# A change to a kernel

A Trainium2 kernel in raw Bass for eight cores. Each change is traced through the code before it is run; then its result is given, and at the end why.

## The inputs

From the reference program:

~~~python
kernel_name = 'mk_prb_d2_jaxref_1024_593dd6'
~~~

The reference program's inputs, by name, type and shape, before any split over the cores:

~~~text
L0_attn_x: float32 [8, 2048, 1024]
L0_attn_conv_w: float32 [1024, 1, 4]
L0_attn_conv_b: float32 [1024]
L0_attn_in_proj_w: float32 [320, 1024]
L0_attn_in_proj_b: float32 [320]
L0_attn_A_log: float32 [64]
L0_attn_out_proj_w: float32 [1024, 64]
L0_attn_out_proj_b: float32 [1024]
L0_ffn_gate_w: float32 [8, 1024]
L0_ffn_gate_bias: float32 [8]
L0_ffn_w1: float32 [8, 1024, 1024]
L0_ffn_w3: float32 [8, 1024, 1024]
L0_ffn_w2: float32 [8, 1024, 1024]
L0_ffn_sw1: float32 [2048, 1024]
L0_ffn_sw3: float32 [2048, 1024]
L0_ffn_sw2: float32 [1024, 2048]
L1_attn_Wq: float32 [1024, 1024]
L1_attn_Wk: float32 [1024, 1024]
L1_attn_Wv: float32 [1024, 1024]
L1_attn_Wo: float32 [1024, 1024]
L1_ffn_router_w: float32 [8, 1024]
L1_ffn_w1: float32 [8, 4096, 1024]
L1_ffn_b1: float32 [8, 4096]
L1_ffn_w2: float32 [8, 1024, 4096]
L1_ffn_b2: float32 [8, 1024]
~~~

## The kernel

This version passes the check below. Parts that the changes do not touch are left out, as marked.

~~~python
import numpy as np
import itertools
from contextlib import ExitStack
import concourse.bass as bass
import concourse.mybir as mybir
from concourse.bass_utils import run_bass_kernel_spmd
F32 = mybir.dt.float32
BF16 = mybir.dt.bfloat16
I32 = mybir.dt.int32
U32 = mybir.dt.uint32
AF = mybir.ActivationFunctionType
ALU = mybir.AluOpType
AX = mybir.AxisListType
D = 1024
T = 2048
# ... lines 16 to 21 left out
CW = 512
NCH = T // CW
NTT = T // 128
# ... lines 25 to 27 left out
NBLK = T // 64
NQ = NTT * NBLK
VG = 256
TS = 256
NTILE = 23
NFT = F1 // 128
NCK = 16
CKE = 128 * 4096
# ... lines 36 to 42 stand in the diff
PD = 3 * DS
class Sig:
    def __init__(self, h):
        self.h = h
# ... lines 47 to 57 left out
        for _ in g:
            raise AssertionError("a part has more steps than were counted")
def build():
    nc = bass.Bass("TRN2", target_bir_lowering=False)
    def ext(name, shape):
        return nc.dram_tensor(name, shape, F32, kind="ExternalInput").ap()
# ... lines 64 to 81 left out
    d_wo = ext("wo", [D, D])
    d_lw = [ext(f"l1w{i}", [NE * CKE]) for i in range(NCK)]
# ... lines 84 to 92 stand in the diff
            return ctx.enter_context(nc.sbuf_tensor(name, shape, dt))
        def ps(name, shape, dt, ctx):
            return ctx.enter_context(nc.psum_tensor(name, shape, dt))
        def sig(name):
            return Sig(top.enter_context(nc.semaphore(name)))
        xn = sb("xn", [128, KT * T], BF16)
# ... lines 99 to 101 left out
        rowi = sb("rowi", [128, 128], BF16)
        coli = sb("coli", [128, 128], BF16)
# ... lines 104 to 107 left out
        thr = sb("thr", [128, NE], F32)
# ... lines 109 to 114 stand in the diff
        negE = sb("negE", [128, NBLK * 64], BF16)
        eps_ln = sb("eps_ln", [128, 1], F32)
        qscale = sb("qscale", [128, 1], F32)
        def xnv(k, c):
            return xn[:, k * T + c * CW: k * T + (c + 1) * CW]
# ... lines 120 to 127 stand in the diff
                self.tef = sb(f"{name}_tef", [128, NTILE], F32)
                self.logits, self.exp_in, self.exp_out, self.chosen_ok, self.ranks, self.placed, self.gates = (
                    sig(f"{name}_{n}") for n in ("lg", "xi", "xo", "ch", "rk", "pl", "gk"))
# ... lines 131 to 199 left out
            def place(self, v, rk, only_new):
# ... lines 201 to 212 left out
                v.tensor_reduce(ap(self.nt8, 0, (1, NE), (1, 1)), ap(self.cmp8, 0, (NE, NE), (1, NE)),
                                axis=AX.X, op=ALU.add)
# ... lines 215 to 222 left out
                v.tensor_reduce(ap(self.tef, 0, (1, NTILE), (1, 1)), ap(self.cmpt, 0, (NE, NTILE), (1, NE)),
                                axis=AX.X, op=ALU.add)
# ... lines 225 to 233 left out
                if only_new:
                    v.memset(self.new[:, 0:1], 1.0)
                    v.tensor_tensor(self.new[:, 1:NTILE], self.tef[:, 1:NTILE], self.tef[:, 0:NTILE - 1], ALU.not_equal)
                    v.tensor_scalar(self.cmpt[:, 0:NTILE], self.tef[:], float(CKE), float(-NE * CKE), ALU.mult, ALU.add)
# ... lines 238 to 240 left out
                    v.tensor_scalar(self.te[:], self.cmpt[:, 0:NTILE], float(NE * CKE), None, ALU.add)
                else:
# ... lines 243 to 263 stand in the diff
        with nc.Block("init", no_gpsimd_drain=True) as blk, \
                nc.sbuf_tensor("blkx_tmp", [128, NBLK * 64], BF16) as blkx, \
                nc.sbuf_tensor("rmod_tmp", [128, 1], BF16) as rmod:
            @blk.sync
            def _(s):
                s.dma_start(out=gbias_tok[:], in_=d_gbias).then_inc(s_ldb.h, 16)
                s.dma_start(out=b1_sb[:], in_=d_b1).then_inc(s_b1.h, 16)
            @blk.gpsimd
            def _(g):
                g.iota(rowi[:, :], [[0, 128]], channel_multiplier=1,
                       allow_small_or_imprecise_dtypes=True)
                g.iota(coli[:, :], [[1, 128]], channel_multiplier=0,
                       allow_small_or_imprecise_dtypes=True)
                g.iota(blkx[:, :], [[1, NBLK], [0, 64]], channel_multiplier=0,
                       allow_small_or_imprecise_dtypes=True)
                g.drain().then_inc(s_iota.h, 1)
                for dst, src in [(gatew_b, d_gatew), (routerw_b, d_routerw)]:
                    g.dma_start(out=dst[:].rearrange("p (k m) -> p k m", k=KT),
                                in_=src.rearrange("(k p) m -> p k m", p=128)).then_inc(s_ldg.h, 16)
                g.dma_start(out=b2_sb[:], in_=d_b2).then_inc(s_ldg.h, 16)
            @blk.vector
            def _(v):
                v.memset(ones[:], 1.0)
                v.memset(eps_ln[:], EPS_LN)
                v.memset(qscale[:], 0.125)
                v.wait_ge(s_iota.h, 1)
                v.tensor_tensor(ustr[:], rowi[:], coli[:], ALU.is_lt)
                v.tensor_scalar(thr[:], coli[:, 0:NE], float(TS), 0.5, ALU.mult, ALU.add)
# ... lines 292 to 298 stand in the diff
                                blkx[:], ALU.is_equal)
                v.drain()
                v.tensor_scalar(negE[:], negE[:], -1.0, None, ALU.mult)
        s_ldw, s_wm, s_taps, s_cb, s_cbe, s_z, s_zero = (
            sig(n) for n in ("s_ldw", "s_wm", "s_taps", "s_cb", "s_cbe", "s_z", "s_zero"))
        x_ld = [sig(f"x_ld{i}") for i in range(3)]
        x_st = [sig(f"x_st{i}") for i in range(3)]
        ln_v, ln_s, ln_n, ln_t, ln_e = (sig(n) for n in ("ln_v", "ln_s", "ln_n", "ln_t", "ln_e"))
        ip_mm, ip_ev, ss_a, ss_v, ss_y = (sig(n) for n in ("ip_mm", "ip_ev", "ss_a", "ss_v", "ss_y"))
        sh_h, sh_s, sh_m, sd_mm, sd_ev = (sig(n) for n in ("sh_h", "sh_s", "sh_m", "sd_mm", "sd_ev"))
# ... lines 309 to 321 left out
        def stage_front():
            with ExitStack() as ctx, nc.Block("l0front", no_gpsimd_drain=True) as blk:
                r0.tables(ctx)
                hs = sb("hs", [128, 16 * D], BF16, ctx)
                sup = [sb(f"sup{i}", [128, 4096], BF16, ctx) for i in range(2)]
                taps = sb("taps", [128, DCONV * KT * PD], BF16, ctx)
                xt = [sb(f"xt{i}", [128, D], F32, ctx) for i in range(3)]
# ... lines 329 to 350 left out
                zsrc = hs[:, 12 * D:14 * D]
# ... lines 352 to 356 left out
                @blk.sync
                def _(s):
                    s.dma_start(out=inpw.rearrange("p (k m) -> p k m", k=KT),
                                in_=d_inpw.rearrange("(k p) m -> p k m", p=128)).then_inc(s_ldw.h, 16)
# ... lines 361 to 366 stand in the diff
                        s.dma_start(out=xt[tt % 3][:], in_=d_x[tt * 128:(tt + 1) * 128, :]).then_inc(x_ld[tt % 3].h, 16)
# ... lines 368 to 373 stand in the diff
                            n = NTT + i
                            if i >= 3:
                                s.wait_ge(x_st[n % 3].h, 16 * (i // 3))
                            s.dma_start(out=xt[n % 3][:], in_=d_x[i * 128:(i + 1) * 128, :]).then_inc(x_ld[n % 3].h, 16)
# ... lines 378 to 385 left out
                def _(g):
# ... lines 387 to 396 left out
                    g.wait_ge(r0.placed.h, 1)
                    for n in range(4):
                        for i in range(8):
                            r0.scatter(g, (n * 8 + i) // NTT, (n * 8 + i) % NTT)
                        chunk_in(g, 2 + n)
                    g.wait_ge(s_sc.h, 16 * 2 * NTT)
# ... lines 403 to 408 stand in the diff
                @blk.tensor
                def _(t):
# ... lines 411 to 432 left out
                    mm.then_inc(r0.logits.h, 1)
# ... lines 434 to 450 left out
                    t.wait_ge(r0.chosen_ok.h, 1)
                    t.wait_ge(s_cbe.h, 1)
                    t.matmul(P[3][:, 0:NC8], ustr[:], r0.chosen[:], start=True, stop=True)
                    t.matmul(P[3][:, NC8:2 * NC8], ones[:], r0.chosen[:], start=True, stop=True).then_inc(r0.ranks.h, 1)
                    for h in range(2):
# ... lines 456 to 470 left out
                        t.wait_ge(r0.placed.h, 1)
# ... lines 472 to 559 left out
                def _(s):
                    s.wait_ge(s_ldw.h, 16 * 5)
                    s.activation(asml[:, 0:1], alog[:], AF.Exp).then_inc(ss_a.h, 1)
                    for i in range(NTT + 1):
                        if i < NTT:
                            s.wait_ge(ln_v.h, i + 1)
                            s.activation(rs[i % 2][:], mv[i % 2][:, 1:2], AF.Sqrt, bias=eps_ln[:]).then_inc(ln_s.h, 1)
                        if i >= 1:
                            tt = i - 1
                            s.wait_ge(ln_t.h, tt + 1)
                            s.activation(xn[:].rearrange("p (k t) -> p k t", k=KT)[:, :, tt * 128:(tt + 1) * 128],
                                         P[tt % 2][:].bitcast(BF16).rearrange("p (k t) -> p k t", k=KT),
                                         AF.Copy).then_inc(ln_e.h, 1)
                    s.wait_ge(r0.exp_in.h, 1)
                    s.activation(r0.l[:], r0.l[:], AF.Exp).then_inc(r0.exp_out.h, 1)
                    for _ in weave(up_act(s, 0), 32, ssm_act(s), 4 * NCH):
                        pass
                    for _ in up_act(s, 1):
                        pass
                @blk.vector
                def _(v):
                    v.memset(zsrc, 0.0).then_inc(s_z.h, 1)
# ... lines 582 to 636 left out
                    for c in range(NCH):
                        for m, (dst, mw) in enumerate(((dc, 128), (bb, DS))):
                            n = 2 * c + m
                            v.wait_ge(ip_mm.h, n + 1)
                            v.tensor_scalar(dst[:, c * CW:(c + 1) * CW], P[4 + n % 4][0:mw, :], pb[0:mw, 2 + m:3 + m], None,
                                            ALU.add)
                            if c == NCH - 1:
                                v.drain()
                                v.tensor_copy(dst[:, T - 1:T], pb[0:mw, m:m + 1])
# ... lines 646 to 651 stand in the diff
                                pass
# ... lines 653 to 655 left out
                        for i in range(NTT // 2):
                            tt = h * (NTT // 2) + i
                            x = xt[(NTT + tt) % 3]
# ... lines 659 to 661 left out
                            for dh in range(2):
                                v.tensor_add(x[:, dh * CW:(dh + 1) * CW], x[:, dh * CW:(dh + 1) * CW], P[2 * (tt % 2) + dh][:])
                            v.drain().then_inc(sd_ev.h, 1)
        e_t, e_te, e_h, e_s, e_m, e_y, e_ye = (
# ... lines 666 to 672 stand in the diff
                xgr = [sb(f"e_xgr{i}", [128, 2 * D], BF16, ctx) for i in range(2)]
# ... lines 674 to 680 stand in the diff
                @blk.gpsimd
                def _(g):
                    def weights_in(i):
                        with g.register(f"l0_tile{i}") as r:
                            g.reg_load(r, r0.te[0:1, i:i + 1])
                            at = g.snap(r, donate=True, min_val=0, max_val=(NE - 1) * CKE)
                            for ck in range(NCK0):
                                if i and ck < 4:
                                    g.wait_ge(e_h.h, (i - 1) * NFT0 + 2 * (ck + 1))
                                elif i:
# ... lines 691 to 700 stand in the diff
                    def slots_in(i):
                        if i >= 2:
                            s.wait_ge(e_t.h, 2 * (i - 1))
                        s.dma_start(out=xgr[i % 2][:].rearrange("p (r d) -> p r d", r=2),
# ... lines 705 to 721 stand in the diff
                        t.wait_ge(e_x[i % 2].h, 16 * (i // 2 + 1))
                        for z in range(2):
                            if 2 * i + z:
                                t.wait_ge(e_te.h, 2 * i + z)
                            for k4 in range(4):
                                for sh in range(2):
                                    mm = t.transpose(TB[:, k4 * TS + sh * 128: k4 * TS + (sh + 1) * 128],
# ... lines 729 to 732 left out
                    for i in range(NTILE):
# ... lines 734 to 747 left out
                        for dh in range(2):
                            t.wait_ge(e_l[4 + dh].h, 16 * (i + 1))
                            if i:
                                t.wait_ge(e_ye.h, (i - 1) * 4 + 2 * dh + 2)
# ... lines 752 to 759 left out
                def _(s):
                    for n in range(NTILE * NFT0):
                        s.wait_ge(e_h.h, n + 1)
                        if n >= 2:
                            s.wait_ge(e_m.h, n - 1)
                        s.activation(sil[n % 2][:], H[n % 3][:, 0:TS], AF.Silu).then_inc(e_s.h, 1)
                @blk.vector
                def _(v):
                    def turn(i):
                        for z in range(2):
# ... lines 770 to 775 stand in the diff
                            v.wait_ge(e_s.h, n + 1)
                            v.wait_ge(e_h.h, n + 1)
                            v.tensor_mul(hT[:, ft * TS:(ft + 1) * TS], sil[n % 2][:], H[n % 3][:, TS:2 * TS]).then_inc(e_m.h, 1)
                        if i + 1 < NTILE:
                            turn(i + 1)
# ... lines 781 to 793 stand in the diff
        aw_k = [sig(f"aw_k{i}") for i in range(2)]
        def stage_mid(wv_s, wq_s, wk_s):
# ... lines 796 to 802 stand in the diff
                TB = [ps(f"m_tb{i}", [128, D], BF16, ctx) for i in range(2)]
                LG = ps("m_lg", [128, NC8], F32, ctx)
# ... lines 805 to 832 stand in the diff
                                in_=d_wq[:, 0:128].rearrange("(k p) m -> p k m", p=128)).then_inc(aw_q[0].h, 16)
                    g.dma_start(out=wk_s[0][:].rearrange("p (k m) -> p k m", k=KT),
                                in_=d_wk[:, 0:128].rearrange("(k p) m -> p k m", p=128)).then_inc(aw_k[0].h, 16)
                @blk.tensor
                def _(t):
                    for i in range(NTT + 1):
                        if i < NTT:
                            t.wait_ge(md_n.h, i + 1)
# ... lines 841 to 852 left out
                    mm.then_inc(r1.logits.h, 1)
                    t.wait_ge(r1.chosen_ok.h, 1)
                    t.matmul(RK[:, 0:NC8], ustr[:], r1.chosen[:], start=True, stop=True)
                    t.matmul(RK[:, NC8:2 * NC8], ones[:], r1.chosen[:], start=True, stop=True).then_inc(r1.ranks.h, 1)
                    t.wait_ge(r1.gates.h, 1)
# ... lines 858 to 863 left out
                def _(s):
                    xn3 = xn[:].rearrange("p (k t) -> p k t", k=KT)
                    for i in range(NTT + 1):
                        if i < NTT:
                            s.wait_ge(md_v.h, i + 1)
                            s.activation(rs[i % 2][:], mv[i % 2][:, 1:2], AF.Sqrt, bias=eps_ln[:]).then_inc(md_s.h, 1)
                        if i >= 1:
                            tt = i - 1
                            s.wait_ge(md_t.h, tt + 1)
                            s.activation(xn3[:, :, tt * 128:(tt + 1) * 128],
                                         TB[tt % 2][:].rearrange("p (k t) -> p k t", k=KT), AF.Copy).then_inc(md_e.h, 1)
                    s.wait_ge(r1.exp_in.h, 1)
                    s.activation(r1.g[:, NTT:2 * NTT], r1.g[:, NTT:2 * NTT], AF.Exp).then_inc(r1.exp_out.h, 1)
                    for h in range(2):
                        s.wait_ge(md_gt.h, h + 1)
                        s.activation(gt[:, h * D:(h + 1) * D], TB[h][0:NE, :], AF.Copy).then_inc(md_gte.h, 1)
                @blk.vector
                def _(v):
                    for i in range(NTT + 1):
# ... lines 883 to 893 stand in the diff
                            v.bn_aggr(mv[i % 2][:], st[:].rearrange("p (c s) -> p c s", s=6))
                            v.drain().then_inc(md_v.h, 1)
                        if i >= 1:
# ... lines 897 to 902 left out
                            v.drain().then_inc(md_n.h, 1)
# ... lines 904 to 906 left out
        qk_mm, qk_ev, vp_mm, vp_ev, st_mm, st_es, st_sg, bt_v, bt_s, bt_tr, bt_cp = (
            sig(n) for n in ("qk_mm", "qk_ev", "vp_mm", "vp_ev", "st_mm", "st_es", "st_sg", "bt_v", "bt_s",
                             "bt_tr", "bt_cp"))
        at_s, at_p, at_o, at_oc = (sig(n) for n in ("at_s", "at_p", "at_o", "at_oc"))
        o_st = [sig(f"o_st{i}") for i in range(NCH)]
        o_ld = sig("o_ld")
        f_x, f_t, f_te, f_h, f_g, f_w, f_ye = (
            sig(n) for n in ("f_x", "f_t", "f_te", "f_h", "f_g", "f_w", "f_ye"))
# ... lines 915 to 921 stand in the diff
            first = {}
# ... lines 923 to 939 left out
            n_up, n_tr, n_dn = [], [0], []
# ... lines 941 to 962 left out
            with ExitStack() as ctx, nc.Block("layer1", no_gpsimd_drain=True) as blk:
                o_pair = sb("o_pair", [128, T], BF16, ctx)
                pt_e = [sb(f"pt_e{i}", [128, CW], BF16, ctx) for i in range(3)]
                pt_o = [sb(f"pt_o{i}", [128, CW], BF16, ctx) for i in range(3)]
                es = [sb(f"es{i}", [128, CW], F32, ctx) for i in range(NES)]
                mu = [sb(f"mu{i}", [128, NQ], F32, ctx) for i in range(2)]
                sg = [sb(f"sg{i}", [128, NQ], F32, ctx) for i in range(2)]
# ... lines 970 to 983 stand in the diff
                NU = NTT * NCH
# ... lines 985 to 1066 left out
                def prep_act(s, u):
                    bank = itertools.count(first[u])
                    def stats(par, j0, j1):
                        for j in range(j0, j1):
                            e_ = (u * 2 + par) * NU + j
                            s.wait_ge(st_mm.h, e_ + 1)
                            if e_ >= NES:
                                s.wait_ge(st_sg.h, e_ - NES + 1)
                            s.activation(es[e_ % NES][:], PB[next(bank) % 2][:], AF.Exp).then_inc(st_es.h, 1)
# ... lines 1076 to 1079 left out
                    def turn_sums(z):
# ... lines 1081 to 1083 left out
                        for c in range(NCH):
                            s.wait_ge(bt_tr.h, z * NCH + c + 1)
                            s.activation(btr2[uz % 2][r:r + NBLK, c * CW:(c + 1) * CW], PB[next(bank) % 2][0:NBLK, :],
                                         AF.Copy).then_inc(bt_cp.h, 1)
# ... lines 1088 to 1094 left out
                    if u % 2 == 0:
                        if u >= 4:
                            s.wait_ge(at_o.h, (u - 2) * NCH * NTT)
                        for tt in range(NTT):
                            s.wait_ge(vp_mm.h, (u // 2) * NTT + tt + 1)
                            s.activation(v_t[(u // 2) % 2][:, tt * VG:(tt + 1) * VG], PB[next(bank) % 2][:, 0:VG],
                                         AF.Copy).then_inc(vp_ev.h, 1)
# ... lines 1102 to 1105 left out
                    for c in range(NCH):
                        if u and c == NCH - 1:
                            logs(2 * u - 1)
                        for z, dst in enumerate((q2[u % 2], k2[u % 2])):
                            s.wait_ge(qk_mm.h, u * 2 * NCH + c * 2 + z + 1)
                            if z == 0:
                                s.activation(dst[:, c * CW:(c + 1) * CW], PB[next(bank) % 2][:], AF.Copy,
                                             scale=qscale[:]).then_inc(qk_ev.h, 1)
                            else:
                                s.activation(dst[:, c * CW:(c + 1) * CW], PB[next(bank) % 2][:],
                                             AF.Copy).then_inc(qk_ev.h, 1)
# ... lines 1117 to 1126 left out
                def prep_dve(v, u):
                    def stats(par, j0, j1):
                        z = u * 2 + par
                        for j in range(j0, j1):
# ... lines 1131 to 1134 left out
                            v.tensor_reduce(bass.AP(sg[par], j * 8, [[NQ, 128], [1, 8], [1, 1]]), src,
                                            axis=AX.X, op=ALU.add).then_inc(st_sg.h, 1)
# ... lines 1137 to 1214 left out
                def out_act(s, u):
                    for qc in range(NCH):
# ... lines 1217 to 1225 left out
                        if u == NPAIR - 1:
                            s.activation(xn[:, u * T + qc * CW: u * T + (qc + 1) * CW], OB[:], AF.Copy).then_inc(at_oc.h, 1)
                        else:
                            if u:
                                s.wait_ge(o_st[qc].h, 16 * u)
                            s.activation(o_pair[:, qc * CW:(qc + 1) * CW], OB[:], AF.Copy).then_inc(at_oc.h, 1)
# ... lines 1232 to 1320 left out
                def ffn_act(s):
                    yield
                    s.wait_ge(f_b.h, 1)
                    for i in range(NTILE):
                        for m in range(16):
                            n = n_up[i] + m
                            s.wait_ge(f_h.h, i * 16 + m + 1)
                            for f2 in range(2):
                                ft = 2 * m + f2
                                a = s.activation(hT[:, ft * TS:(ft + 1) * TS], FB[n % 3][:, f2 * TS:(f2 + 1) * TS], AF.Gelu,
# ... lines 1331 to 1334 left out
                        for dh in range(2):
                            for fg in range(4):
# ... lines 1337 to 1347 stand in the diff
                        for z in range(2):
                            n = n_tr[i] + z
                            v.wait_ge(f_t.h, 2 * i + z + 1)
                            v.tensor_copy(xgT[:, z * 4 * TS:(z + 1) * 4 * TS], FB[n % 3][:].bitcast(BF16)).then_inc(f_te.h, 1)
# ... lines 1352 to 1366 left out
                def ffn_pool(g):
# ... lines 1368 to 1386 left out
                    for i in range(NTILE):
                        for k in range(8):
                            chunk_in(i * NCK + k + NRING)
                        yield
# ... lines 1391 to 1403 stand in the diff
                LEAD = 40
                @blk.sync
                def _(s):
                    def slots_in(i):
                        if i:
                            s.wait_ge(f_t.h, 2 * i)
                        s.dma_start(out=xgr[:].rearrange("p (r d) -> p r d", r=2),
                                    in_=d_xg[i * TS:(i + 1) * TS, :].rearrange("(r p) d -> p r d", p=128)
                                    ).then_inc(f_x.h, 16)
                    for i in range(2):
# ... lines 1414 to 1419 stand in the diff
                            at = s.snap(r, donate=True, min_val=0, max_val=(NE - 1) * CKE)
                            for ck in PRECAST:
# ... lines 1422 to 1424 left out
                                s.dma_start(out=ring[c % NRING],
                                            in_=d_lwb[ck][bass.ds(at, CKE)].rearrange("(p f) -> p f", p=128)
                                            ).then_inc(f_l[c % NRING].h, 16)
                                if ck == PRECAST[-1] and i + 1 < NTILE:
                                    slots_in(i + 1)
                @blk.gpsimd
                def _(g):
# ... lines 1432 to 1437 stand in the diff
                def _(t):
                    for _ in weave(attention(prep_pe, out_pe, t), N_ATT, ffn_pe(t), N_FFN, LEAD):
                        pass
                @blk.scalar
                def _(s):
                    for _ in weave(attention(prep_act, out_act, s), N_ATT, ffn_act(s), N_FFN, LEAD):
                        pass
                @blk.vector
                def _(v):
                    v.memset(msk[:], 1.0)
                    v.drain()
                    v.memset(bass.AP(msk, 0, [[NQ, 128], [NBLK, NTT], [1, 1]]), 0.0)
                    v.wait_ge(s_b1.h, 16)
                    tmp = hT[:].bitcast(F32)[:, 0:NTILE * NFT]
                    for e in range(NE):
                        by_tile = bass.AP(r1.tef, 0, [[NTILE, 128], [1, NTILE], [0, NFT]])
                        row = bass.AP(b1_sb, e * NFT, [[NE * NFT, 128], [0, NTILE], [1, NFT]])
                        dst = b1t[:] if e == 0 else tmp
                        v.scalar_tensor_tensor(dst.rearrange("p (i f) -> p i f", f=NFT), by_tile, float(e), row,
                                               ALU.is_equal, ALU.mult)
                        v.drain()
                        if e:
                            v.tensor_add(b1t[:], b1t[:], tmp)
                            v.drain()
# ... lines 1462 to 1476 stand in the diff
                                s.wait_ge(c_o[tt % 3].h, 16 * (tt // 3))
                            s.dma_start(out=xr[tt % 3][:], in_=d_x1[tt * 128:(tt + 1) * 128, :]).then_inc(c_x[tt % 3].h, 16)
                        if tt >= 2:
                            z = tt - 2
                            s.wait_ge(c_a.h, z + 1)
# ... lines 1482 to 1506 stand in the diff
                                         wo_k[k][:, h * CW:(h + 1) * CW], start=(k == 0), stop=False)
                            mm = t.matmul(CB[tt % 3][h][:], gt[:, tt * 128:(tt + 1) * 128], b2_sb[:, h * CW:(h + 1) * CW],
                                          start=False, stop=True)
                        mm.then_inc(c_mm.h, 1)
                @blk.vector
                def _(v):
                    for tt in range(NTT):
                        x = xr[tt % 3]
# ... lines 1515 to 1527 stand in the diff
        q2 = [sb(f"q2_{i}", [128, T], BF16) for i in range(2)]
        k2 = [sb(f"k2_{i}", [128, T], BF16) for i in range(2)]
# ... lines 1530 to 1591 left out
~~~

## The check

Each version is built for the chip and then run in the instruction-level simulator with its race detector on. The run must end, and the outputs must be finite and agree with the reference within bounds. A version can fail by a data race, a semaphore race, a deadlock, NaN or inf, wrong values, a read of memory that it has not written, or a refusal by the build. The simulator fills memory that was never written with NaN and refuses most reads of bytes that still belong to an earlier tile.

## Change 1, to the kernel above

~~~diff
--- before.py
+++ after.py
@@ -36,7 +36,7 @@
 NRING = 4
 NC8 = NTT * NE
 PRECAST = range(4, 8)
-NES = 8
+NES = 7
 ST_LEAD, LN_AT, SUM_AT, BT_AT = 6, 10, 12, 24
 NCK0 = 6
 NFT0 = 8
@@ -84,9 +84,9 @@
     d_b1 = ext("l1b1", [128, NE * NFT])
     d_b2 = ext("l1b2", [NE, D])
     d_lwb = {ck: nc.dram_tensor(f"l1w_bf{ck}", [NE * CKE], BF16).ap() for ck in PRECAST}
-    d_x1 = nc.dram_tensor("x1_tok", [T, D], F32).ap()
+    d_x1 = nc.dram_tensor("x1_tok", [T + TS, D], F32).ap()
     d_xg = nc.dram_tensor("x_slots", [NTILE * TS, D], BF16).ap()
-    d_ys = nc.dram_tensor("y_slots", [NTILE * TS, D], F32).ap()
+    d_of = [nc.dram_tensor(f"slot_of{i}", [NTILE * TS, 2], I32).ap() for i in range(2)]
     d_o = nc.dram_tensor("o_pairs", [NH // 2, 128, T], BF16).ap()
     with ExitStack() as top:
         def sb(name, shape, dt, ctx=top):
@@ -109,6 +109,8 @@
         gatew_b = sb("gatew_b", [128, KT * NE], BF16)
         routerw_b = sb("routerw_b", [128, KT * NE], BF16)
         gbias_tok = sb("gbias_tok_s", [128, NE], F32)
+        tokf = sb("tokf", [128, NTT], F32)
+        noof = sb("noof", [128, NTILE * 2 * 2], I32)
         b1_sb = sb("b1_sb", [128, NE * NFT], F32)
         b2_sb = sb("b2_sb", [NE, D], BF16)
         gt = sb("gt", [8, T], BF16)
@@ -120,8 +122,13 @@
         def ap(t, off, *dims):
             return bass.AP(t, off, [[t.shape[1], 128]] + [list(d) for d in dims])
         class Routing:
-            def __init__(self, name):
+            def __init__(self, name, d_slot):
                 self.name = name
+                self.d_slot = d_slot
+                self.of = sb(f"{name}_of", [128, 2 * NTT * 2], I32)
+                self.slot = sb(f"{name}_slot", [128, NTILE * 2 * 2], I32)
+                self.of_ok, self.of_sc, self.slot_ld = (sig(f"{name}_{n}") for n in ("ofok", "ofsc", "sld"))
+                self.added = [sig(f"{name}_add{i}") for i in range(2)]
                 self.g = sb(f"{name}_g", [128, 2 * NTT], F32)
                 self.pos = sb(f"{name}_pos", [128, 2 * NTT], I32)
                 self.te = sb(f"{name}_te", [128, NTILE], I32)
@@ -243,21 +250,47 @@
                     v.tensor_scalar(self.te[:], self.tef[:], float(CKE), None, ALU.mult)
                 v.tensor_copy(self.pos[:], self.posf[:])
                 v.drain().then_inc(self.placed.h, 1)
+                v.tensor_copy(ap(self.of, 0, (2 * NTT, 2), (2, NTT)), ap(tokf, 0, (0, 2), (1, NTT)))
+                v.tensor_copy(self.of[:].bitcast(F32).rearrange("p (n c) -> p n c", c=2)[:, :, 1],
+                              self.g[:])
+                v.drain().then_inc(self.of_ok.h, 1)
             def spread(self, v):
                 for z in range(2):
                     v.tensor_tensor(self.by_token(self.oh[z]), self.by_token(self.oh[z]),
                                     ap(self.g, z * NTT, (1, NTT), (0, NE)), ALU.mult)
                 v.drain()
                 v.tensor_add(self.gk[:], self.oh[0][:], self.oh[1][:]).then_inc(self.gates.h, 1)
+            def scatter_of(self, g):
+                g.wait_ge(self.of_ok.h, 1)
+                for col in range(2 * NTT):
+                    g.indirect_dma_start(out=self.d_slot[:, :],
+                                         out_offset=bass.IndirectOffsetOnAxis(ap=self.pos[:, col:col + 1], axis=0),
+                                         in_=self.of[:, 2 * col:2 * col + 2], in_offset=None).then_inc(self.of_sc.h, 16)
+            def slots_of(self, s):
+                s.wait_ge(self.of_sc.h, 16 * 2 * NTT)
+                s.dma_start(out=self.slot[:].rearrange("p (n c) -> p n c", c=2),
+                            in_=self.d_slot.rearrange("(n p) c -> p n c", p=128)).then_inc(self.slot_ld.h, 16)
+            def slot_gate(self, i, sh):
+                return self.slot[:].bitcast(F32)[:, (2 * i + sh) * 2 + 1:(2 * i + sh) * 2 + 2]
+            def add_rows(self, g, i, sh, rows):
+                if i:
+                    g.wait_ge(self.added[0].h, 16 * i)
+                    g.wait_ge(self.added[1].h, 16 * i)
+                c = (2 * i + sh) * 2
+                g.indirect_dma_start(out=d_x1[:, :],
+                                     out_offset=bass.IndirectOffsetOnAxis(ap=self.slot[:, c:c + 1], axis=0),
+                                     in_=rows, in_offset=None, compute_op=ALU.add).then_inc(self.added[sh].h, 16)
             def scatter(self, g, z, tt):
                 col = z * NTT + tt
                 g.indirect_dma_start(out=d_xg[:, :],
                                      out_offset=bass.IndirectOffsetOnAxis(ap=self.pos[:, col:col + 1], axis=0),
                                      in_=xn_tok[:, tt * D:(tt + 1) * D], in_offset=None).then_inc(s_sc.h, 16)
         s_sc = sig("s_sc")
-        r0 = Routing("r0")
-        r1 = Routing("r1")
+        r0 = Routing("r0", d_of[0])
+        r1 = Routing("r1", d_of[1])
         s_iota = sig("s_iota")
+        s_noof = sig("s_noof")
+        s_ofz = sig("s_ofz")
         s_ldg = sig("s_ldg")
         s_ldb = sig("s_ldb")
         s_b1 = sig("s_b1")
@@ -292,7 +325,14 @@
                 v.tensor_tensor(ident[:], rowi[:], coli[:], ALU.is_equal)
                 v.tensor_tensor(identf[:], rowi[:], coli[:], ALU.is_equal)
                 v.tensor_scalar(rmod[:], rowi[:, 0:1], 64.0, None, ALU.is_ge)
+                v.memset(noof[:], 0)
+                v.scalar_tensor_tensor(tokf[:], coli[:, 0:NTT], 128.0, bass.AP(rowi, 0, [[128, 128], [0, NTT]]),
+                                       ALU.mult, ALU.add)
                 v.drain()
+                for half in range(2):
+                    v.tensor_scalar(bass.AP(noof, 2 * half, [[4 * NTILE, 128], [4, NTILE]]),
+                                    bass.AP(rowi, 0, [[128, 128], [0, NTILE]]), float(T + 128 * half), None, ALU.add)
+                v.drain().then_inc(s_noof.h, 1)
                 v.scalar_tensor_tensor(rmod[:], rmod[:], -64.0, rowi[:, 0:1], ALU.mult, ALU.add)
                 v.drain()
                 v.tensor_tensor(negE[:], bass.AP(rmod, 0, [[1, 128], [0, NBLK * 64]]),
@@ -361,6 +401,7 @@
                     for dst, src in [(convw, d_convw), (convb, d_convb), (inpb, d_inpb), (alog, d_alog)]:
                         s.dma_start(out=dst[:], in_=src).then_inc(s_ldw.h, 16)
                     s.wait_ge(s_z.h, 1)
+                    s.wait_ge(s_noof.h, 1)
                     for tt in range(NTT):
                         if tt >= 3:
                             s.wait_ge(ln_n.h, tt - 2)
@@ -368,6 +409,11 @@
                         for i in range(tt * NTILE // NTT, (tt + 1) * NTILE // NTT):
                             s.dma_start(out=d_xg[i * TS:(i + 1) * TS, :].rearrange("(p r) d -> p (r d)", p=128),
                                         in_=zsrc).then_inc(s_zero.h, 16)
+                    for d in d_of:
+                        s.dma_start(out=d.rearrange("(n p) c -> p n c", p=128),
+                                    in_=noof[:].rearrange("p (n c) -> p n c", c=2)).then_inc(s_ofz.h, 16)
+                    for h in range(TS // 128):
+                        s.dma_start(out=d_x1[T + h * 128:T + (h + 1) * 128, :], in_=zsrc.bitcast(F32)).then_inc(s_ofz.h, 16)
                     s.wait_ge(ln_n.h, NTT)
                     for i in range(NTT + 2):
                         if i < NTT:
@@ -403,6 +449,9 @@
                     g.dma_start(out=sdn[:], in_=d_sdn).then_inc(s_sdn.h, 16)
                     for n in range(6, 16):
                         chunk_in(g, n)
+                        if n == 8:
+                            g.wait_ge(s_ofz.h, 16 * (2 + TS // 128))
+                            r0.scatter_of(g)
                         if n >= 9 and done < FRONT_CAST:
                             cast1(g, done)
                             done += 1
@@ -646,6 +695,7 @@
                             v.drain().then_inc(ip_ev.h, 1)
                     r0.place(v, P[3], True)
                     v.wait_ge(s_zero.h, 16 * NTILE)
+                    v.wait_ge(s_ofz.h, 16 * (2 + TS // 128))
                     for h in range(2):
                         if h == 0:
                             for _ in weave(up_dve(v, 0), 32, ssm_dve(v), 4 * NCH):
@@ -666,7 +716,6 @@
             sig(n) for n in ("e_t", "e_te", "e_h", "e_s", "e_m", "e_y", "e_ye"))
         e_x = [sig(f"e_x{i}") for i in range(2)]
         e_l = [sig(f"e_l{i}") for i in range(NCK0)]
-        e_st = [sig(f"e_st{i}") for i in range(4)]
         def stage_experts0():
             with ExitStack() as ctx, nc.Block("l0exp", no_gpsimd_drain=True) as blk:
                 w = [sb(f"e_w{i}", [128, 4096], BF16, ctx) for i in range(NCK0)]
@@ -674,7 +723,7 @@
                 xgT = sb("e_xgT", [128, KT * TS], BF16, ctx)
                 hT = sb("e_hT", [128, NFT0 * TS], BF16, ctx)
                 sil = [sb(f"e_sil{i}", [128, TS], F32, ctx) for i in range(2)]
-                y_sb = [sb(f"e_ysb{i}", [128, CW], F32, ctx) for i in range(4)]
+                y_sb = [sb(f"e_ysb{i}", [128, D], F32, ctx) for i in range(2)]
                 H = [ps(f"e_h{i}", [128, 2 * TS], F32, ctx) for i in range(3)]
                 TB = ps("e_tb", [128, 4 * TS], BF16, ctx)
                 Y = [ps(f"e_yp{i}", [128, CW], F32, ctx) for i in range(4)]
@@ -691,10 +740,18 @@
                                     g.wait_ge(e_y.h, (i - 1) * 2 + ck - 3)
                                 g.dma_start(out=w[ck][:], in_=d_l0w[ck][bass.ds(at, CKE)].rearrange("(p f) -> p f", p=128),
                                             bounds_check="skip_entire_dma").then_inc(e_l[ck].h, 16)
+                    def rows_out(i):
+                        for sh in range(2):
+                            g.wait_ge(e_ye.h, i * 4 + 3 + sh)
+                            if i == 0:
+                                g.wait_ge(r0.slot_ld.h, 16)
+                            r0.add_rows(g, i, sh, y_sb[sh][:])
                     weights_in(0)
                     for i in range(1, NTILE):
                         weights_in(i)
+                        rows_out(i - 1)
                         cast1(g, FRONT_CAST + i - 1)
+                    rows_out(NTILE - 1)
                     cast1(g, N_CAST1 - 1)
                 @blk.sync
                 def _(s):
@@ -705,17 +762,9 @@
                                     in_=d_xg[i * TS:(i + 1) * TS, :].rearrange("(r p) d -> p r d", p=128)
                                     ).then_inc(e_x[i % 2].h, 16)
                     slots_in(0)
-                    slots_in(1)
-                    for i in range(NTILE):
-                        if i + 2 < NTILE:
-                            slots_in(i + 2)
-                        for q in range(4):
-                            s.wait_ge(e_ye.h, i * 4 + q + 1)
-                            r_ = i * TS + (q % 2) * 128
-                            s.dma_start(out=d_ys[r_:r_ + 128, (q // 2) * CW:(q // 2 + 1) * CW], in_=y_sb[q][:]
-                                        ).then_inc(e_st[q].h, 16)
-                    for q in range(4):
-                        s.wait_ge(e_st[q].h, 16 * NTILE)
+                    r0.slots_of(s)
+                    for i in range(1, NTILE):
+                        slots_in(i)
                 @blk.tensor
                 def _(t):
                     def turn(i):
@@ -770,6 +819,7 @@
                             v.wait_ge(e_t.h, 2 * i + z + 1)
                             v.tensor_copy(xgT[:, z * 4 * TS:(z + 1) * 4 * TS], TB[:]).then_inc(e_te.h, 1)
                     turn(0)
+                    v.wait_ge(r0.slot_ld.h, 16)
                     for i in range(NTILE):
                         for ft in range(NFT0):
                             n = i * NFT0 + ft
@@ -781,13 +831,13 @@
                         for dh in range(2):
                             v.wait_ge(e_y.h, 2 * i + dh + 1)
                             for sh in range(2):
-                                q = 2 * dh + sh
                                 if i:
-                                    v.wait_ge(e_st[q].h, 16 * i)
-                                v.tensor_copy(y_sb[q][:], Y[q][:]).then_inc(e_ye.h, 1)
+                                    v.wait_ge(r0.added[sh].h, 16 * i)
+                                v.tensor_scalar(y_sb[sh][:, dh * CW:(dh + 1) * CW], Y[2 * dh + sh][:], r0.slot_gate(i, sh),
+                                                None, ALU.mult).then_inc(e_ye.h, 1)
         md_v, md_s, md_n, md_t, md_e, md_gt, md_gte = (
             sig(n) for n in ("md_v", "md_s", "md_n", "md_t", "md_e", "md_gt", "md_gte"))
-        m_x, m_g, m_st = ([sig(f"{n}{i}") for i in range(3)] for n in ("m_x", "m_g", "m_st"))
+        m_x = [sig(f"m_x{i}") for i in range(3)]
         wo_ld = sig("wo_ld")
         aw_v = sig("aw_v")
         aw_q = [sig(f"aw_q{i}") for i in range(2)]
@@ -796,7 +846,6 @@
             with ExitStack() as ctx, nc.Block("mid", no_gpsimd_drain=True) as blk:
                 r1.tables(ctx)
                 xt = [sb(f"m_xt{i}", [128, D], F32, ctx) for i in range(3)]
-                yr = [[sb(f"m_yr{z}_{i}", [128, D], F32, ctx) for i in range(3)] for z in range(2)]
                 st = sb("m_stt", [128, 12], F32, ctx)
                 mv = [sb(f"m_mv{i}", [128, 2], F32, ctx) for i in range(2)]
                 rs = [sb(f"m_rs{i}", [128, 1], F32, ctx) for i in range(2)]
@@ -805,28 +854,14 @@
                 RK = ps("m_rk", [128, 2 * NC8], F32, ctx)
                 @blk.sync
                 def _(s):
-                    for i in range(NTT + 2):
-                        if i < NTT:
-                            if i >= 3:
-                                s.wait_ge(m_st[i % 3].h, 16 * (i // 3))
-                                s.wait_ge(md_n.h, i - 2)
-                            s.dma_start(out=xt[i % 3][:], in_=d_x1[i * 128:(i + 1) * 128, :]).then_inc(m_x[i % 3].h, 16)
-                        if i >= 2:
-                            tt = i - 2
-                            s.wait_ge(md_v.h, tt + 1)
-                            s.dma_start(out=d_x1[tt * 128:(tt + 1) * 128, :], in_=xt[tt % 3][:]).then_inc(m_st[tt % 3].h, 16)
-                    for i in range(3):
-                        s.wait_ge(m_st[i].h, 16 * ((NTT - i + 2) // 3))
+                    for i in range(2):
+                        s.wait_ge(r0.added[i].h, 16 * NTILE)
+                    for i in range(NTT):
+                        if i >= 3:
+                            s.wait_ge(md_n.h, i - 2)
+                        s.dma_start(out=xt[i % 3][:], in_=d_x1[i * 128:(i + 1) * 128, :]).then_inc(m_x[i % 3].h, 16)
                 @blk.gpsimd
                 def _(g):
-                    for tt in range(NTT):
-                        if tt >= 3:
-                            g.wait_ge(md_v.h, tt - 2)
-                        for z in range(2):
-                            col = z * NTT + tt
-                            g.indirect_dma_start(out=yr[z][tt % 3][:], out_offset=None, in_=d_ys[:, :],
-                                                 in_offset=bass.IndirectOffsetOnAxis(ap=r0.pos[:, col:col + 1], axis=0)
-                                                 ).then_inc(m_g[tt % 3].h, 16)
                     g.dma_start(out=wv_s[:].rearrange("p (k m) -> p k m", k=KT),
                                 in_=d_wv[:, 0:VG].rearrange("(k p) m -> p k m", p=128)).then_inc(aw_v.h, 16)
                     g.dma_start(out=wq_s[0][:].rearrange("p (k m) -> p k m", k=KT),
@@ -883,11 +918,6 @@
                         if i < NTT:
                             x = xt[i % 3]
                             v.wait_ge(m_x[i % 3].h, 16 * (i // 3 + 1))
-                            v.wait_ge(m_g[i % 3].h, 32 * (i // 3 + 1))
-                            for z in range(2):
-                                v.scalar_tensor_tensor(x[:], yr[z][i % 3][:], r0.g[:, z * NTT + i:z * NTT + i + 1], x[:],
-                                                       ALU.mult, ALU.add)
-                                v.drain()
                             v.bn_stats(st[:, 0:6], x[:, 0:CW])
                             v.bn_stats(st[:, 6:12], x[:, CW:D])
                             v.drain()
@@ -915,7 +945,6 @@
         f_b = sig("f_b")
         f_l = [sig(f"f_l{i}") for i in range(NRING)]
         f_lc = [sig(f"f_lc{i}") for i in range(NRING)]
-        f_st = [sig(f"f_st{i}") for i in range(2)]
         NPAIR = NH // 2
         def stage_l1(ring, wv_s, wq_s, wk_s, q2, k2, v_t, wo_k):
             kinds = []
@@ -970,14 +999,14 @@
                 lml = sb("lml", [128, 2 * NQ], F32, ctx)
                 dl = sb("dl", [128, NQ], F32, ctx)
                 bw = sb("bw", [128, NQ], F32, ctx)
-                msk = sb("msk", [128, NQ], F32, ctx)
+                msk = sb("msk", [128, NQ], BF16, ctx)
                 zt = sb("zt", [128, NTT], F32, ctx)
                 btr2 = [sb(f"btr2_{i}", [128, T], BF16, ctx) for i in range(2)]
                 hT = sb("hT", [128, NFT * TS], BF16, ctx)
                 xgr = sb("xgr", [128, 2 * D], BF16, ctx)
                 xgT = sb("xgT", [128, KT * TS], BF16, ctx)
                 b1t = sb("b1t", [128, NTILE * NFT], F32, ctx)
-                y_sb = [sb(f"y_sb{i}", [128, CW], F32, ctx) for i in range(2)]
+                y_sb = [sb(f"y_sb{i}", [128, D], F32, ctx) for i in range(2)]
                 SE, SO, OB = (ps(n, [128, CW], F32, ctx) for n in ("at_se", "at_so", "at_ob"))
                 PB = [ps(f"at_pb{i}", [128, CW], F32, ctx) for i in range(2)]
                 FB = [ps(f"fb{i}", [128, CW], F32, ctx) for i in range(3)]
@@ -1337,11 +1366,12 @@
                                 if fg == 3:
                                     s.wait_ge(f_w.h, i * 8 + dh * 4 + 4)
                                     for sh in range(2):
-                                        y = i * 4 + dh * 2 + sh
-                                        if y >= 2:
-                                            s.wait_ge(f_st[y % 2].h, 16 * (y // 2))
-                                        s.activation(y_sb[y % 2][:], FB[(n_dn[i] + 2 * dh + sh) % 3][:],
-                                                     AF.Copy).then_inc(f_ye.h, 1)
+                                        if i == 0:
+                                            s.wait_ge(r1.slot_ld.h, 16)
+                                        elif dh == 0:
+                                            s.wait_ge(r1.added[sh].h, 16 * i)
+                                        s.activation(y_sb[sh][:, dh * CW:(dh + 1) * CW], FB[(n_dn[i] + 2 * dh + sh) % 3][:],
+                                                     AF.Copy, scale=r1.slot_gate(i, sh)).then_inc(f_ye.h, 1)
                                 yield
                 def ffn_dve(v):
                     def turn(i):
@@ -1391,13 +1421,12 @@
                         yield
                         for dh in range(2):
                             for fg in range(4):
-                                if fg == 3:
+                                if dh == 1 and fg == 3:
                                     for sh in range(2):
-                                        y = i * 4 + dh * 2 + sh
-                                        g.wait_ge(f_ye.h, y + 1)
-                                        r_ = i * TS + sh * 128
-                                        g.dma_start(out=d_ys[r_:r_ + 128, dh * CW:(dh + 1) * CW], in_=y_sb[y % 2][:]
-                                                    ).then_inc(f_st[y % 2].h, 16)
+                                        g.wait_ge(f_ye.h, i * 4 + 3 + sh)
+                                        if i == 0:
+                                            g.wait_ge(r1.slot_ld.h, 16)
+                                        r1.add_rows(g, i, sh, y_sb[sh][:])
                                 chunk_in(i * NCK + 8 + dh * 4 + fg + NRING)
                                 yield
                 N_FFN = 1 + NTILE * 10
@@ -1414,6 +1443,7 @@
                         s.wait_ge(s_cast1[i].h, 16 * N_CAST1 // 2)
                     s.wait_ge(s_sc.h, 16 * 4 * NTT)
                     slots_in(0)
+                    r1.slots_of(s)
                     for i in range(NTILE):
                         with s.register(f"l1_tile{i}") as r:
                             s.reg_load(r, r1.te[0:1, i:i + 1])
@@ -1432,6 +1462,7 @@
                     for z in range(2):
                         for tt in range(NTT):
                             r1.scatter(g, z, tt)
+                    r1.scatter_of(g)
                     for _ in weave(attention(prep_pool, out_pool, g), N_ATT, ffn_pool(g), N_FFN, LEAD):
                         pass
                 @blk.tensor
@@ -1462,15 +1493,16 @@
                     v.drain().then_inc(f_b.h, 1)
                     for _ in weave(attention(prep_dve, out_dve, v), N_ATT, ffn_dve(v), N_FFN, LEAD):
                         pass
-        c_x, c_g, c_o = ([sig(f"{n}{i}") for i in range(3)] for n in ("c_x", "c_g", "c_o"))
-        c_mm, c_ev, c_a = (sig(n) for n in ("c_mm", "c_ev", "c_a"))
+        c_x, c_o = ([sig(f"{n}{i}") for i in range(3)] for n in ("c_x", "c_o"))
+        c_mm, c_a = (sig(n) for n in ("c_mm", "c_a"))
         def stage_sum(wo_k):
             with ExitStack() as ctx, nc.Block("sum", no_gpsimd_drain=True) as blk:
                 xr = [sb(f"xr{i}", [128, D], F32, ctx) for i in range(3)]
-                yr = [[sb(f"yr{z}_{i}", [128, D], F32, ctx) for i in range(3)] for z in range(2)]
                 CB = [[ps(f"cb{i}_{h}", [128, CW], F32, ctx) for h in range(2)] for i in range(3)]
                 @blk.sync
                 def _(s):
+                    for i in range(2):
+                        s.wait_ge(r1.added[i].h, 16 * NTILE)
                     for tt in range(NTT + 2):
                         if tt < NTT:
                             if tt >= 3:
@@ -1482,25 +1514,13 @@
                             s.dma_start(out=d_y[z * 128:(z + 1) * 128, :], in_=xr[z % 3][:]).then_inc(c_o[z % 3].h, 16)
                     for i in range(3):
                         s.wait_ge(c_o[i].h, 16 * ((NTT - i + 2) // 3))
-                @blk.gpsimd
-                def _(g):
-                    for i in range(2):
-                        g.wait_ge(f_st[i].h, 16 * 2 * NTILE)
-                    for tt in range(NTT):
-                        if tt >= 3:
-                            g.wait_ge(c_a.h, tt - 2)
-                        for z in range(2):
-                            col = z * NTT + tt
-                            g.indirect_dma_start(out=yr[z][tt % 3][:], out_offset=None, in_=d_ys[:, :],
-                                                 in_offset=bass.IndirectOffsetOnAxis(ap=r1.pos[:, col:col + 1], axis=0)
-                                                 ).then_inc(c_g[tt % 3].h, 16)
                 @blk.tensor
                 def _(t):
                     t.wait_ge(wo_ld.h, 16 * KT)
                     t.wait_ge(o_ld.h, 16)
                     for tt in range(NTT):
                         if tt >= 3:
-                            t.wait_ge(c_ev.h, tt - 2)
+                            t.wait_ge(c_a.h, tt - 2)
                         for h in range(2):
                             for k in range(KT):
                                 t.matmul(CB[tt % 3][h][:], xn[:, k * T + tt * 128: k * T + (tt + 1) * 128],
@@ -1515,13 +1535,7 @@
                         v.wait_ge(c_x[tt % 3].h, 16 * (tt // 3 + 1))
                         v.wait_ge(c_mm.h, tt + 1)
                         v.tensor_add(x[:, 0:CW], x[:, 0:CW], CB[tt % 3][0][:])
-                        v.tensor_add(x[:, CW:D], x[:, CW:D], CB[tt % 3][1][:]).then_inc(c_ev.h, 1)
-                        v.wait_ge(c_g[tt % 3].h, 32 * (tt // 3 + 1))
-                        v.drain()
-                        v.scalar_tensor_tensor(x[:], yr[0][tt % 3][:], r1.g[:, tt:tt + 1], x[:], ALU.mult, ALU.add)
-                        v.drain()
-                        v.scalar_tensor_tensor(x[:], yr[1][tt % 3][:], r1.g[:, NTT + tt:NTT + tt + 1], x[:],
-                                               ALU.mult, ALU.add).then_inc(c_a.h, 1)
+                        v.tensor_add(x[:, CW:D], x[:, CW:D], CB[tt % 3][1][:]).then_inc(c_a.h, 1)
         stage_front()
         stage_experts0()
         v_t = [sb(f"v_t{i}", [128, NTT * VG], BF16) for i in range(2)]
~~~

### Trace

1. Hunks in order.
   - `NES` goes 8 to 7 (`es` ring).
   - `d_x1` grows to T+TS rows, `d_ys` goes, and two `d_of` tables [5888, 2] arrive.
   - New SBUF: `tokf`, `noof`; per Routing `of`, `slot`. New semaphores: `of_ok`, `of_sc`, `slot_ld`, `added[2]`.
   - `place` fills `of`. New methods: `scatter_of`, `slots_of`, `slot_gate`, `add_rows`.
   - Init builds `tokf`/`noof` and signals `s_noof`. Front stores defaults and zero rows under `s_ofz`, and issues `r0.scatter_of` at n == 8.
   - Layer-0 experts: `y_sb` becomes 2 x [128, D], gate applied at evacuation, rows added by `rows_out`; `e_st` goes.
   - Mid: `yr`, `m_g`, `m_st` and the write-back go.
   - Layer 1: `msk` becomes BF16, `y_sb` widens, gate is applied by ScalarE, `f_st` goes.
   - Sum: gather, `c_g`, `c_ev` go.

2. Defaults. `noof` has rows of 92 words. Offset `2 * half`, step 4, count 23 hits word (2i+half)*2, which `slot[:, c:c+1]` reads with c = (2*i + sh)*2. The value is 2048+128*half+p, at most 2303, the last row of 2304. `rowi` is at most 127, exact in BF16. The gate word stays 0 from `v.memset(noof[:], 0)`, and a drain separates the memset from the strided writes. `tokf` = 128*tt+p in F32, at most 2047. The closing drain carries `s_noof`. Closed.

3. Does `of` match `pos`? The copy writes z*32 + 2*tt, and `scatter_of` reads 2*col = 2*(16z+tt), the same word. The gate goes through an F32 view, so its bits are kept. Is `g` final in `place`? Its producer is left out. `spread`, printed whole, only reads `g`; it does not finish it. The remaining routing lines decide this and are not visible, so no fault is claimed. Both copies are followed by a drain with `of_ok`.

4. Defaults against scattered entries. `s_ofz` gets 2 + 2 DMAs, 64 in all; `g.wait_ge(s_ofz.h, 16 * (2 + TS // 128))` asks for 64, so all have landed. The same queue later runs `r1.scatter_of`, after that wait. `of_sc` reaches 16*32 = 512 and `slots_of` waits for 512. The table load then signals 16. Closed by full counts.

5. `zsrc` is 2*D BF16 columns, so the F32 view is [128, 1024], as each zero-row store needs. VectorE holds its rewrite of `hs` behind both `s_zero` and the full `s_ofz`. Sync issues these stores before `s.wait_ge(ln_n.h, NTT)` and needs only the init signal, so the pool wait at n == 8 is not circular.

6. Can two adds lose a sum? The Trainium skill's DMA page says indices inside one accumulating DMA must be unique, and that nothing holds the bytes between an accumulate's read and its write. One tile serves one expert (`te` picks one weight set per tile), and a token picks an expert once, so tokens within a tile differ. Empty slots of half 0 map to 2048..2175 and of half 1 to 2176..2303. Thus the two unordered adds of a tile are disjoint. For tile 1 both `added` must be 16, for tile 11 both 176, for tile 22 both 352. Half 1's wait on `added[0]` was already met before half 0 was issued. Each semaphore has one DMA in flight. Closed by the two waits in `add_rows`.

7. Are the front's ordinary `d_x1` rows landed before the first add? Those stores and their final waits are left out. The old mid stage read them with no wait on them, so that order was already needed by the end of front. The zero rows are covered by step 4.

8. Layer-0 `y_sb`. The `e_ye` order is dh0sh0, dh0sh1, dh1sh0, dh1sh1. Pool waits 4i+3 for half 0 and 4i+4 for half 1, so both column halves are written. VectorE waits `added[sh]` at 16*i before refilling. The gate operand is a [128, 1] F32 SBUF scalar with one PSUM tensor input: legal. `slot_ld` is waited by VectorE before tile 0 and by pool in `rows_out(0)`.

9. Is there a cycle? Pool runs weights 1, rows 0, weights 2, rows 1. `weights_in(2)` needs `e_y` 3 and 4; PE needs `e_ye` 2 and 4, from tile 0, which needs no add. Tile 1's evacuation needs `added` 16, from rows 0, issued before `weights_in(2)`. Rows 1 needs `e_ye` 7 and 8, which follow. `weights_in(3)` needs tile 2's matmuls and `e_ye` 8, again available. At the end, rows 21 comes after `weights_in(22)`, then rows 22. Sync no longer waits on stores; `slots_in(22)` waits `e_t` 42. No cycle.

10. Removed tail waits. The old sync ended with `e_st` at 16*NTILE; now experts0 can end with the last adds still reading `y_sb`. Mid's sync waits both `added` at 368 before `xt` loads, and VectorE starts from `m_x`. Pool, however, loads `wv_s`, `wq_s`, `wk_s` at once. Do these overlap the old `y_sb`? With stack placement, `y_sb` starts 49152+8192+4096+4096+2048 = 67584 bytes above the stage base. `v_t`, `q2`, `k2` occupy the first 32768; the three weight groups would take 12288 more, ending at 45056 if next. Their allocation lines are left out; a ring placed before them could change that. Open risk, not a shown overlap.

11. Mid: a reload at i waits `md_n` at i-2, the normalisation of tile i-3, VectorE's last use of that buffer. `m_x[i % 3]` has one load per turn. All mid reads of `d_x1` are consumed before layer 1's adds.

12. Layer 1: at dh 0 ScalarE waits `added[sh]` 16*i, or `slot_ld` for tile 0; dh 1 fills the other half. Pool adds at dh 1, fg 3 after `f_ye` 4i+3 and 4i+4, before tile i+1's evacuation. `scatter_of` precedes the weave, so sync's `slots_of` completes. A per-partition F32 scale is legal. Reused `d_xg` rows in empty slots are finite and get gate 0.

13. `NES` 7: ScalarE waits `st_sg` at e_-6 before entry e_, which frees entry e_-7. The lead is 6; the woven order that could block is partly left out. `msk` holds exact 0 and 1 in BF16; its readers are left out. Layer-1 growth is 1680 - 2048 - 1024 + 4096 = 2704 bytes; the total cannot be formed. Semaphores: 12 added, 16 removed.

14. Sum: sync waits both `added` at 368 before reading `d_x1`. `c_a` now rides the second add; ScalarE/VectorE queues are strict FIFO and the old `c_ev` covered the same pair for PE. PE waits `c_a` at tt-2, freeing `CB` of tt-3; the store waits z+1. Closed.

15. Weighing: no certain fault appears. The riskiest new access is the read-modify-write of `d_x1`, closed by `g.wait_ge(self.added[0].h, 16 * i)` and its twin plus the distinct padding rows. Remaining doubts are the unwaited last `y_sb` read under pool's early loads, then space, then the shorter `es` ring. The forecast is a pass.

Verdict before the run: it passes the check (chance of passing: 74 in 100).

### Result

The version passed the check.

## Why change 1 passed

A near version failed with a data race:

~~~text
RaceCondition: Single-core race (core 0)
WRITE(hs) without proper synchronization with prior op READ(hs) that updates s_ofz to 64, but this WRITE only waited on s_ofz >= 0. The prior op is SDMA packets on HWDGE queue of SP (qSPDynamicHW) engines 0,1,2,3,4,5,6,7,8,9,10,11,12,13,14,15 (#49 on engine 0).
Prior Instruction I-159 :  SP DMACopy out=[dt.float32@x1_tok_set+2228224:[[1024, 128], [1, 1024]]] in=[dt.float32@hs_set+6144:[[8192, 128], [1, 1024]]] queue=qSPDynamicHW mode=Copy oob_is_err=True cce_op=AluOpType.bypass single_packet=False ant_dge_precooked=True  update:S[s_ofz]+=16
[cut]
~~~

From that version to this one:

~~~diff
--- before.py
+++ after.py
@@ -696,4 +696,5 @@
                     r0.place(v, P[3], True)
                     v.wait_ge(s_zero.h, 16 * NTILE)
+                    v.wait_ge(s_ofz.h, 16 * (2 + TS // 128))
                     for h in range(2):
                         if h == 0:
~~~

The passing version could most easily have broken in the reuse of `hs`. The two new stores of zero rows to `d_x1` read `zsrc = hs[:, 12 * D:14 * D]`, and VectorE later overwrites `hs`. The near version lacks one line, `v.wait_ge(s_ofz.h, 16 * (2 + TS // 128))`. Its VectorE waits only for `s_zero`, and that semaphore counts the `d_xg` stores issued before these.

The message names I-159, an SP copy from `hs_set+6144` to `x1_tok_set+2228224`. The source is float32 column 12 * D / 2 = 6144. The destination is row 2228224 / 1024 = 2176 = T + 128, which is the h = 1 store. It raises `s_ofz` to 64, while the write to `hs` had waited for 0. The writing instruction is cut from the message; likely it is one of VectorE's writes after `r0.place`.

Pool's own wait for 64 does not by itself order VectorE. The deciding rule is in the Trainium skill's DMA page: only the full increment shows that a transfer is done. Four DMAs give 4 * 16 = 64, the count the restored line asks for. The chip was not run.

The trace in hindsight. The forecast was right. Step 5 decided it: it names `s_ofz` as VectorE's guard on the rewrite of `hs`, the line whose removal races. Step 15 ranked the `d_x1` accumulate as riskiest instead.

One phrase in step 5 is false: "needs only the init signal". Sync also waits for `s_z`, and for `ln_n` up to 13 at tt = 15. No cycle shows: VectorE raises `s_z` with its first instruction, and ScalarE's printed loop goes through every tile before its wait for `r0.exp_in`; the lines that raise `ln_n` are left out.

Steps 3, 7, 10, 11 and 13 lean on left-out lines; step 6 assumes that a token picks an expert once. For the checker, the pass settles the `y_sb` overlap, the space, the 7-deep `es` ring and the BF16 `msk`.

To carry over. When a change adds DMAs that read a buffer a later stage overwrites, check that the overwriting engine itself waits for the full count of the new DMAs' semaphore, or for a later signal or barrier of an engine that did; a wait on another engine alone, or on earlier DMAs of the same queue, does not cover them.
